# A change to a kernel

A Trainium2 kernel in raw Bass. Each change is traced through the code before it is run; then its result is given, and at the end why.

## The inputs

From the reference program:

~~~python
kernel_name = 'mk_audio_tower_d1_tok_audfeat512_r4_aff45f'
~~~

The reference program's inputs, by name, type and shape:

~~~text
x: float32 [32, 256, 64]
L0_tok_W: float32 [128, 320]
L0_tok_b: float32 [128]
L0_tok_gamma: float32 [128]
L0_tok_beta: float32 [128]
L0_attn_qkv_w: float32 [128, 384]
L0_attn_qkv_b: float32 [384]
L0_attn_rpb: float32 [16, 25]
L0_attn_proj_w: float32 [128, 128]
L0_attn_proj_b: float32 [128]
L0_ffn_Wg: float32 [128, 8]
L0_ffn_bg: float32 [8]
L0_ffn_W1: float32 [8, 128, 512]
L0_ffn_b1: float32 [8, 512]
L0_ffn_W2: float32 [8, 512, 128]
L0_ffn_b2: float32 [8, 128]
~~~

## The kernel

This version passes the check below. Parts that the changes do not touch are left out, as marked.

~~~python
import concourse.bass as bass
from concourse import mybir
from concourse.alu_op_type import AluOpType as ALU
from contextlib import ExitStack
F32 = mybir.dt.float32
F16 = mybir.dt.float16
I32 = mybir.dt.int32
ACT = mybir.ActivationFunctionType
AX = mybir.AxisListType
B, S, D = 32, 256, 64
TAPS = 5
L = S - TAPS + 1
C = 128
NTOK = B * L
# ... lines 15 to 17 left out
NE, FF = 8, 512
FC = FF // C
EPS = 1e-5
QSCALE = float(HD) ** -0.5
CB = 2
CT = CB * L
NC = B // CB
TT = 126
TPC = CT // TT
# ... lines 27 to 35 left out
TOP = 2
BLK = 384
SPT = BLK // 128
NB = (TOP * NTOK + NE * (BLK - 1)) // BLK
REGION = NTOK + BLK
META = 4
ROW = C + META
MAXB = -(-NTOK // BLK)
WBUF = 2
# ... lines 45 to 53 left out
ALONE = NC - 4
GATED = [(c, c + 1) for c in range(0, ALONE, 2)] + [(c,) for c in range(ALONE, NC)]
GATE_OF = {c: i for i, cs in enumerate(GATED) for c in cs}
ENDS_WITH = {cs[-1]: i for i, cs in enumerate(GATED)}
GTILES = 2 * TPC
# ... lines 59 to 64 stand in the diff
LATE = [c for c in range(NC) if STORE_AT[c] > NB + 2]
SCALED_AT = {(c, j): FETCH_AT[c] - 1 + c % 2 + j for c in range(NC) if c not in LATE for j in range(TOP)}
ADDED_AT = {cj: at + 1 for cj, at in SCALED_AT.items()}
ROUND_UP = 2.0 ** 23
def view(t, parts, offset, *dims, part0=0):
    row = 1
    for n in t.shape[1:]:
        row *= n
    return bass.AP(tensor=t[:].tensor, offset=offset + part0 * row, ap=[[row, parts], *[list(d) for d in dims]])
def tower(nc, x, tok_W, tok_b, tok_gamma, tok_beta, qkv_w, qkv_b, rpb, proj_w, proj_b,
          Wg, bg, W1, b1, W2, b2, out):
    ctx = ExitStack()
    with ctx:
        def sb(name, shape, dt=F32):
            return ctx.enter_context(nc.sbuf_tensor(name, shape, dt))
        def sem(name):
            return ctx.enter_context(nc.semaphore(name))
        ident = sb("ident", [128, 128])
# ... lines 83 to 103 left out
        before = sb("before", [TT, TT], F16)
        ones16 = sb("ones16", [TT, TT], F16)
        expert_rank = sb("expert_rank", [TT, NE])
        region = sb("region", [TT, NE])
        result_row = sb("result_row", [TT, TOP, NT], I32)
        pad = sb("pad", [128, SPT, ROW])
# ... lines 110 to 122 left out
        xnT = [sb(f"xnT{i}", [C, CT]) for i in range(2)]
        k = [sb(f"k{i}", [C, CB * LP]) for i in range(2)]
        v = [sb(f"v{i}", [C, CB * LP]) for i in range(2)]
        q_copy = sb("q_copy", [C, CT])
# ... lines 127 to 149 left out
        pool_mem = sb("pool_mem", [128, 4 * SPT * ROW + 2 * BLK + 2 * SPT * C])
# ... lines 151 to 161 left out
        idx = [sb(f"idx{i}", [TT, TOP, GTILES], I32) for i in range(4)]
        gm = sb("gm", [TT, GTILES])
        gs = sb("gs", [TT, GTILES])
        chosen = sb("chosen", [TT, GTILES, NE], F16)
# ... lines 166 to 172 stand in the diff
        tb_m = sb("tb_m", [SEGS, 2])
# ... lines 174 to 187 stand in the diff
        halves1 = view(qk[1], C, 0, [1, NW // 2]).bitcast(F16)
# ... lines 189 to 201 stand in the diff
        results = nc.dram_tensor("results", (TOP * NTOK, C), F32, kind="Internal").ap()
        w_halves = nc.dram_tensor("w_halves", (4, C, NE, FF), F16, kind="Internal").ap()
        banks = ctx.enter_context(nc.psum_tensor("banks", [128, 8 * 512], F32))
        bank = [banks[:, 512 * i:512 * i + 512] for i in range(8)]
        def by_key(first, parts=128):
            return view(banks, parts, 512 * first, [JS, KS], [1, SUB])
# ... lines 208 to 259 left out
        s_gconst = sem("s_gconst")
# ... lines 261 to 276 left out
        s_slot = sem("s_slot")
        s_meta = sem("s_meta")
# ... lines 279 to 284 stand in the diff
        s_whi = sem("s_whi")
        s_wlo = sem("s_wlo")
        s_wst = [sem(f"s_wst{i}") for i in range(WBUF)]
        s_whalves = sem("s_whalves")
        s_xb = [sem(f"s_xb{i}") for i in range(4)]
        s_row = [sem(f"s_row{i}") for i in range(2)]
        s_xbT = sem("s_xbT")
        s_xh = sem("s_xh")
        s_xl = sem("s_xl")
        s_ids = sem("s_ids")
# ... lines 295 to 309 left out
        def wait(eng, semaphore, value):
            if isinstance(value, int) and value <= 0:
                return
            eng.wait_ge(semaphore, value)
# ... lines 314 to 318 left out
        def over_blocks(engine, body):
            for b in range(-3, NB + 3):
                body(b, b % 8, lambda d: 0 <= b + d < NB)
        def sent(b):
            return 16 * SPT * (b // 4 + 1)
        def wait_alone(eng, semaphore, value):
            wait(eng, semaphore, value)
            if not isinstance(value, int):
                eng.sem_inc(s_passed, 1)
# ... lines 328 to 334 stand in the diff
                eng.wait_ge(s_scat[g % 4], ROUTES * (g // 4))
        def group_sent(eng, i):
            for c in GATED[i]:
                eng.wait_ge(s_scat[c % 4], ROUTES * (c // 4 + 1))
        def add_step(eng, c, b, i, semaphore, done):
            if i == 2:
                eng.wait_ge(semaphore, done + 2)
# ... lines 342 to 348 left out
        def tiles_of(i):
            return TPC * len(GATED[i])
        def tile_rows(t, c):
            return t[0:TT, bass.ds(c * TPC, TPC), :]
        def chan_cols(c):
            return chan[:, bass.ds(c * CT, CT)]
        x_flat = x.rearrange("b s d -> (b s) d")
# ... lines 356 to 362 stand in the diff
        ROUTES = 16 * TOP * TPC
        ACT_HI = (1, 2)
# ... lines 365 to 372 left out
        def _(sp):
            def load_x(c, buf, tiles=4):
                sp.dma_start(xin[buf][:, 0:tiles, :],
                             bass.AP(tensor=x.tensor, offset=c * CB * S * D, ap=[[D, 128], [128 * D, tiles], [1, 2 * D]])
                             ).then_inc(s_xin[buf], 16)
# ... lines 378 to 383 left out
            sp.dma_start(vec_nat[7:7 + NE * FC, :], b1.rearrange("e (i f) -> (e i) f", f=C)).then_inc(s_vecs, 16)
# ... lines 385 to 393 left out
            def load_weight(i):
                e, buf = i // 2, i % WBUF
                wait(sp, s_wlo, i - WBUF + 1)
                if i % 2:
                    sp.dma_start(wst[buf].rearrange("p (i c) -> p i c", i=FC),
                                 bass.AP(tensor=W2.tensor, offset=e * C * FF, ap=[[C, C], [C * C, FC], [1, C]])
                                 ).then_inc(s_wld[buf], 16)
                else:
                    sp.dma_start(wst[buf], bass.AP(tensor=W1.tensor, offset=e * C * FF, ap=[[FF, C], [1, FF]])
                                 ).then_inc(s_wld[buf], 16)
            def store_weight(i):
                e, buf = i // 2, i % WBUF
                sp.wait_ge(s_wlo, i + 1)
                for j, part in enumerate((wst_hi[buf], wst_lo[buf])):
                    sp.dma_start(bass.AP(tensor=w_halves.tensor, offset=(2 * (i % 2) + j) * C * NE * FF + e * FF,
                                         ap=[[NE * FF, C], [1, FF]]), part).then_inc(s_wst[buf], 16)
            for i in range(WBUF):
                load_weight(i)
            for c in range(4, NC):
                sp.wait_ge(s_xTp, c - 3)
                if c == NC - 1:
                    row = B * S - 128
                    sp.dma_start(xin[c % 4][0:127, 3, :],
                                 bass.AP(tensor=x.tensor, offset=row * D, ap=[[D, 127], [1, 2 * D]])).then_inc(s_xtail, 16)
# ... lines 418 to 429 left out
            for buf in range(WBUF):
                sp.wait_ge(s_wst[buf], 32 * NC // WBUF)
            sp.dma_start(halves0[:, :].rearrange("c (h n) -> c h n", h=3),
                         w_halves[0:3].rearrange("h c e f -> c h (e f)")).then_inc(s_whalves, 16)
            sp.dma_start(halves1[:, :], w_halves[3].rearrange("c e f -> c (e f)")).then_inc(s_whalves, 16)
# ... lines 435 to 459 stand in the diff
                    sp.wait_ge(s_ysc[b % 4], sent(b))
                wait(sp, s_acc, c - 3)
                for j in range(TOP):
                    sp.dma_start(comb[u][:, j, :].rearrange("p (t c) -> p t c", t=TPC),
                                 results[bass.ds(c * CT + j * NTOK, CT), :].rearrange("(t p) c -> p t c", p=TT)
# ... lines 465 to 485 left out
        def _(pool):
            pool.memset(ident[:, :], 0.0).then_inc(s_const, 1)
# ... lines 488 to 503 left out
            G.iota(expert_rank[:, :], pattern=[[-1, NE]], base=NE, channel_multiplier=0,
                   allow_small_or_imprecise_dtypes=True).then_inc(s_gconst, 1)
            G.iota(region[:, :], pattern=[[REGION, NE]], base=0, channel_multiplier=0,
                   allow_small_or_imprecise_dtypes=True).then_inc(s_gconst, 1)
            G.iota(tb_expert[:, :], pattern=[[0, NGR], [1, NE]], base=-NE, channel_multiplier=0,
                   allow_small_or_imprecise_dtypes=True).then_inc(s_gconst, 1)
            G.iota(tb_id[:, :], pattern=[[1, NB]], base=0, channel_multiplier=0,
                   allow_small_or_imprecise_dtypes=True).then_inc(s_gconst, 1)
            G.iota(result_row[:, :, :], pattern=[[NTOK, TOP], [TT, NT]], base=0, channel_multiplier=1
                   ).then_inc(s_gconst, 1)
            G.memset(eps_c[:, :], EPS).then_inc(s_gconst, 1)
            G.memset(add_rows[:, :], 0.0).then_inc(s_gconst, 1)
            G.memset(ones16[:, :], 1.0).then_inc(s_gconst, 1)
            G.memset(before[:, :], 1.0).then_inc(s_gconst, 1)
            G.memset(counted[:, :, :], 0.0).then_inc(s_gconst, 1)
            G.memset(tb_upto[:, :], 1.0).then_inc(s_gconst, 1)
            G.memset(pad[:, :, :], 0.0).then_inc(s_gconst, 1)
            for j in range(TOP):
                for i in range(4):
                    G.memset(xrow[j][i][:, :, C:ROW], 0.0).then_inc(s_gconst, 1)
            pool.wait_ge(s_gconst, N_GCONST - 5)
            pool.affine_select(out=add_rows[:, :], in_=add_rows[:, :], compare_op=ALU.not_equal, fill=PSCALE,
                               base=0, pattern=[[-1, TT]], channel_multiplier=1).then_inc(s_gconst, 1)
            pool.wait_ge(s_gconst, N_GCONST - 4)
            pool.affine_select(out=add_rows[:, :], in_=add_rows[:, :], compare_op=ALU.is_ge, fill=PSCALE,
                               base=TT - 1, pattern=[[0, TT]], channel_multiplier=-1).then_inc(s_gconst, 1)
            pool.wait_ge(s_gconst, N_GCONST - 3)
            G.iota(pad[:, :, C:C + 1].bitcast(I32), pattern=[[0, SPT], [0, 1]], base=TOP * NTOK, channel_multiplier=0
                   ).then_inc(s_gconst, 1)
            pool.affine_select(out=before[:, :], in_=before[:, :], compare_op=ALU.is_ge, fill=0.0, base=-1,
                               pattern=[[1, TT]], channel_multiplier=-1).then_inc(s_gconst, 1)
            pool.affine_select(out=tb_upto[:, :], in_=tb_upto[:, :], compare_op=ALU.is_ge, fill=0.0, base=0,
                               pattern=[[1, SEGS]], channel_multiplier=-1).then_inc(s_gconst, 1)
            pool.wait_ge(s_gconst, N_GCONST)
            def split_weight(i):
                buf = i % WBUF
                pool.wait_ge(s_wld[buf], 16 * (i // WBUF + 1))
                G.tensor_scalar(wst[buf], wst[buf], WSCALE, None, ALU.mult).then_inc(s_wscaled, 1)
                pool.wait_ge(s_wscaled, i + 1)
                wait(pool, s_wst[buf], 32 * (i // WBUF))
                G.tensor_copy(wst_hi[buf], wst[buf]).then_inc(s_whi, 1)
                pool.wait_ge(s_whi, i + 1)
                G.tensor_tensor(wst_lo[buf], wst[buf], wst_hi[buf], ALU.subtract).then_inc(s_wlo, 1)
            for i in range(NC):
                split_weight(i)
            def send(g):
                buf = g % 4
# ... lines 551 to 555 left out
                i = GATE_OF[g]
                at = TPC * (g - GATED[i][0])
                pool.wait_ge(s_slot, SLS * i + SLS)
                pool.wait_ge(s_rows, g + 1)
                for j in range(TOP):
                    for t in range(TPC):
# ... lines 562 to 567 stand in the diff
                    for i in range(ADDS):
                        add_step(pool, c, b, i, s_add, added_by_pool(c, b) - ADDS).then_inc(s_add, 1)
            def last_products(c, par):
# ... lines 571 to 573 left out
                for b in range(CB):
                    ins = G.tensor_tensor(view(qk[par], C, CT * (KS - JP) + L * b, [CT, JP], [1, L]),
                                          view(q_copy, C, L * b, [0, JP], [1, L]),
                                          view(k[par], C, LP * b + KS - JP, [1, JP], [1, L]), ALU.mult)
                ins.then_inc(s_qk_last, 1)
            def attention(c, par, inside):
# ... lines 580 to 582 left out
                    last_products(c + 2, par)
                if inside(-3) and c - 3 < ALONE:
# ... lines 585 to 591 stand in the diff
                    for k in range(SPT):
                        pool.indirect_dma_start(
                            out=results, out_offset=bass.IndirectOffsetOnAxis(ap=ids[(u - 2) % 4][:, k:k + 1], axis=0),
                            in_=ys[(u - 2) % 4][:, k, :], in_offset=None,
# ... lines 596 to 598 left out
        def _(pe):
# ... lines 600 to 603 left out
            nc.tensor.transpose(bank[7][0:64, 256:384], w_nat[:, 256:320], ident[:, :]).then_inc(s_wT, 1)
# ... lines 605 to 609 left out
            def conv(c, par):
# ... lines 611 to 613 left out
                xh, xl = (x[par][:, :].rearrange("p (b s) -> p b s", b=CB) for x in (xT_hi, xT_lo))
# ... lines 615 to 623 left out
            for c in range(1, 4):
# ... lines 625 to 629 left out
                if c == 1:
                    pe.wait_ge(s_vecs, 96)
                    nc.tensor.transpose(bank[6][:, 0:7 + NE * FC], vec_nat[:, :],
                                        ident[0:7 + NE * FC, 0:7 + NE * FC]).then_inc(s_cols, 1)
# ... lines 634 to 669 left out
            def scores(n):
# ... lines 671 to 673 left out
                wait(pe, s_slot, SLS * (sum(cs[-1] <= n - 3 for cs in GATED) - 1) + 1)
# ... lines 675 to 687 left out
            def spread(c, between):
# ... lines 689 to 703 left out
                for g in range(NG):
                    if g > 1:
# ... lines 706 to 714 stand in the diff
                        pe.wait_ge(s_add_dve, added_by_dve(c, b))
                    for t in range(2 * b, 2 * b + 2):
                        dst = bank[6][0:TT, C * t:C * t + C]
                        for j in SUMS:
                            nc.tensor.matmul(dst, pv[:, CT * j + TT * t:CT * j + TT * t + TT], proj_sb[:, :],
# ... lines 720 to 725 stand in the diff
                    pe.wait_ge(s_xnT, min(g + 5, NC))
                    wait(pe, s_lgb, g)
                for t in tiles:
                    ins = nc.tensor.transpose(bank[0][:, TT * t:TT * t + TT], xrow[0][g % 4][:, t, 0:C],
                                              ident[0:TT, 0:TT])
# ... lines 731 to 738 left out
            def ranks(i, first):
                n = tiles_of(i)
                r = bank[3][0:TT, RANKS:RANKS + n * NE].rearrange("p (t e) -> p t e", t=n)
                if first:
                    pe.wait_ge(s_g, GS * i + GS)
                    wait(pe, s_slot, SLS * i)
                    pe.wait_ge(s_sc, SMS * min(GATED[i][-1] + 3, NC))
# ... lines 746 to 748 left out
                if not first:
                    nc.tensor.matmul(r, ones16[:, :], view(counted, TT, NE * i, [0, n], [1, NE]), start=False, stop=True
                                     ).then_inc(s_rank, 1)
            def attention(c, par, inside):
                def between(g):
                    if g == 1 and inside(2):
                        queries(c + 2)
                    if g < TPC and inside(3) and c + 3 > 1:
# ... lines 757 to 762 stand in the diff
                    spread(c, between)
                else:
# ... lines 765 to 787 left out
            pe.wait_ge(s_const, 8)
            pe.wait_ge(s_pbias, 16)
# ... lines 790 to 813 stand in the diff
                for t in range(SPT):
                    ins = nc.tensor.transpose(bank[4][:, 128 * t:128 * t + 128], xb[buf][:, t, 0:C], ident[:, :])
                ins.then_inc(s_xbT, 1)
# ... lines 817 to 822 stand in the diff
                    dst = bank[i][:, 0:BLK]
                    nc.tensor.matmul(dst, hi, xh[par][:, :], start=True, stop=False)
                    nc.tensor.matmul(dst, hi, xl[par][:, :], start=False, stop=False)
                    nc.tensor.matmul(dst, lo, xh[par][:, :], start=False, stop=True
                                     ).then_inc(s_h, 1)
            def outer(b, par, e):
                pe.wait_ge(s_split, FC * b + FC)
                wait(pe, s_ev, b - 1)
                for t in range(SPT):
                    for i in range(FC):
                        of_expert = (slice(None), bass.ds(e, 1), slice(C * i, C * i + C))
                        hi, lo = (w[of_expert].rearrange("p a c -> p (a c)") for w in (w2_hi, w2_lo))
# ... lines 835 to 840 left out
                        ins = nc.tensor.matmul(dst, act_lo[par][:, a:a + 128], hi,
                                               start=False, stop=(i == FC - 1))
                ins.then_inc(s_y, 1)
            def expert_of(b):
                return nc.tensor.value_load(tab_e[0:1, bass.ds(b, 1)], min_val=0, max_val=NE - 1)
            held = {}
            def experts(b, u, inside):
# ... lines 848 to 858 stand in the diff
            act.wait_ge(s_wT, 1)
            nc.scalar.activation(w_tap[:, 0:2, :].rearrange("p a o -> p (a o)"), bank[7][:, 0:256], ACT.Copy,
# ... lines 861 to 872 left out
            for c in range(1, 4):
                keep_frames(c, c % 2)
                if c == 1:
                    act.wait_ge(s_cols, 1)
                    nc.scalar.copy(cols[:, 0:7 + NE * FC], bank[6][:, 0:7 + NE * FC]).then_inc(s_cols, 1)
# ... lines 878 to 958 left out
            def copy_queries(n):
                act.wait_ge(s_q, n + 1)
                wait(act, s_qk_last, n)
                nc.scalar.copy(q_copy[:, :], bank[1][:, 0:CT]).then_inc(s_q_copy, 1)
# ... lines 963 to 1026 left out
            keep_transposed(1)
            deviations(1, slice(LN_FIRST, NT))
            nc.scalar.preload_act_table_set("natural_log_exp_and_others")
# ... lines 1030 to 1038 stand in the diff
                    wait(act, s_h, FC * b)
# ... lines 1040 to 1045 stand in the diff
                        if i == ACT_HI[0]:
                            wait(act, s_y, b - 1)
                        act.wait_ge(s_h, FC * b + i + 1)
                        nc.scalar.activation(act32[u % 2][:, BLK * i:BLK * i + BLK], bank[i][:, 0:BLK],
                                             ACT.Gelu_apprx_tanh, bias=b1_c[:, bass.ds(e * FC + i, 1)],
                                             scale=1.0 / (XSCALE * WSCALE)).then_inc(s_gelu, 1)
                        if i - 1 in ACT_HI:
                            take = i - 1
                            act.wait_ge(s_gelu, FC * b + take + 1)
# ... lines 1055 to 1073 left out
        def _(dve):
# ... lines 1075 to 1080 left out
            V.tensor_tensor(w_tap_lo[:, :, :], w_tap[:, :, :], w_tap_hi[:, :, :], ALU.subtract).then_inc(s_wtap, 1)
            def lower_frames(c, par):
                wait(dve, s_conv, c - 1)
                dve.wait_ge(s_xT, c + 1)
                V.scalar_tensor_tensor(xT_lo[par][:, :], bank[par][:, :], XSCALE, xT_hi[par][:, :], ALU.mult,
                                       ALU.subtract).then_inc(s_xTlo, 1)
            for c in range(3):
                lower_frames(c, c % 2)
            def stats(c):
                dve.wait_ge(s_relu, c + 1)
                V.bn_stats(bn_st[:, bass.ds(c, 1), :].rearrange("p a s -> p (a s)"), chan_cols(c)).then_inc(s_bnst, 1)
# ... lines 1092 to 1106 left out
            V.tensor_copy(ident16[:, :], ident[:, :]).then_inc(s_bias_half, 1)
            dve.wait_ge(s_bias_half, 2 * HALF + 2)
            V.tensor_tensor(bias_lo[:, :, :], bias[:, :, :], bias_hi[:, :, :], ALU.subtract).then_inc(s_bias_half, 1)
# ... lines 1110 to 1217 left out
            def residual_shift(c):
                dve.wait_ge(s_grstd, c + 1)
                wait(dve, s_rows, c - 1)
                V.scalar_tensor_tensor(gnmr[c % 2][:, :], gmv[c % 2][:, :, 0], -1.0, grstd[c % 2][:, :], ALU.mult, ALU.mult
                                       ).then_inc(s_gnmr, 1)
# ... lines 1223 to 1229 left out
            def gate_less_max(i):
                n = tiles_of(i)
                dve.wait_ge(s_lgb, GATED[i][-1] + 1)
                V.tensor_reduce(gm[:, 0:n], lg[:, 0:n, :], AX.X, ALU.max).then_inc(s_g, 1)
                dve.wait_ge(s_g, GS * i + 1)
                V.tensor_tensor(lg[:, 0:n, :], lg[:, 0:n, :], per_tile(gm, n), ALU.subtract).then_inc(s_g, 1)
            def gate_sum(i):
                n = tiles_of(i)
                dve.wait_ge(s_gexp, i + 1)
                V.tensor_reduce(gs[:, 0:n], pr[:, 0:n, :], AX.X, ALU.add).then_inc(s_g, 1)
# ... lines 1240 to 1243 left out
            def gate_probabilities(i):
                n = tiles_of(i)
                dve.wait_ge(s_g, GS * i + 4)
                V.tensor_tensor(pr[:, 0:n, :], pr[:, 0:n, :], per_tile(gm, n), ALU.mult).then_inc(s_g, 1)
                dve.wait_ge(s_g, GS * i + 5)
            def gate_pick(group, j, i):
# ... lines 1250 to 1254 left out
                done = GS * group + 4 + 5 * j
# ... lines 1256 to 1259 left out
                else:
                    dve.wait_ge(s_g, done + i)
# ... lines 1262 to 1279 left out
            def slot_step(group, i):
                n = tiles_of(group)
                if i == 0:
                    dve.wait_ge(s_rank, group + 1)
                    V.tensor_tensor(slot[:, 0:n, :],
                                    bank[3][0:TT, RANKS:RANKS + n * NE].rearrange("p (t e) -> p t e", t=n),
                                    view(region, TT, 0, [0, n], [1, NE]), ALU.add).then_inc(s_slot, 1)
                elif i == 1:
                    dve.wait_ge(s_slot, SLS * group + 1)
                    V.tensor_tensor(hit[:, :, 0:n, :].rearrange("p j t e -> p j (t e)"),
                                    hot[:, :, 0:n, :].rearrange("p j t e -> p j (t e)"),
                                    view(slot, TT, 0, [0, TOP], [1, n * NE]), ALU.mult).then_inc(s_slot, 1)
                elif i == 2:
                    with nc.allow_low_precision(reason="counts up to 256 are exact in float16"):
                        V.tensor_reduce(fresh[:, :], view(chosen, TT, 0, [1, NE], [NE, n]), AX.X, ALU.add
                                        ).then_inc(s_slot, 1)
                elif i == 3:
                    dve.wait_ge(s_slot, SLS * group + 2)
                    V.tensor_reduce(pos[:, :, 0:n], hit[:, :, 0:n, :], AX.X, ALU.add).then_inc(s_slot, 1)
                elif i == 4:
                    dve.wait_ge(s_slot, SLS * group + 3)
                    V.tensor_tensor(counted[:, group + 1, :], counted[:, group, :], fresh[:, :], ALU.add
                                    ).then_inc(s_slot, 1)
                elif i == 5:
                    dve.wait_ge(s_slot, SLS * group + 4)
# ... lines 1305 to 1310 stand in the diff
                        for i in ((0,), (1,), (2, 3), (4, 5))[g - 4]:
                            slot_step(ENDS_WITH[c - 2], i)
                if inside(0):
                    weigh(c, par, slots_between)
                    add_up(c)
# ... lines 1316 to 1321 stand in the diff
                    softmax_less_max(c + 1)
                if inside(2):
# ... lines 1324 to 1331 left out
                if gated is not None:
                    gate_sum(gated)
                    gate_reciprocal(gated)
# ... lines 1335 to 1384 stand in the diff
                    dve.wait_ge(s_ysc[b % 4], sent(b - 4))
                V.scalar_tensor_tensor(
                    ys[b % 4][:, :, :], bank[5 + par][:, 0:BLK].rearrange("p (k c) -> p k c", k=SPT),
                    1.0 / (HSCALE * WSCALE), view(b2_sb, 128, e * C, [0, SPT], [1, C]), ALU.mult, ALU.add
                    ).then_inc(s_ev, 1)
            def result_rows(b, buf):
                if b >= 4:
                    dve.wait_ge(s_ysc[buf], sent(b - 4))
                V.tensor_copy(ids[buf][:, :], xb[buf][:, :, C:C + 1].bitcast(I32).rearrange("p k a -> p (k a)")
                              ).then_inc(s_ids, 1)
            def lower_input(b, par):
                dve.wait_ge(s_xh, b + 1)
                V.scalar_tensor_tensor(xl[par][:, :], bank[4][:, 0:BLK], XSCALE, xh[par][:, :], ALU.mult,
                                       ALU.subtract).then_inc(s_xl, 1)
            def upper(b, par, i):
                dve.wait_ge(s_gelu, FC * b + i + 1)
                V.tensor_scalar(act_hi[par][:, BLK * i:BLK * i + BLK], act32[par][:, BLK * i:BLK * i + BLK], HSCALE,
                                None, ALU.mult).then_inc(s_hi32, 1)
# ... lines 1403 to 1410 left out
            def add_result(c, j):
# ... lines 1412 to 1414 left out
                    dve.wait_ge(s_sum, c + 1)
                V.tensor_tensor(rows, rows, comb[c % 4][:, j, :].rearrange("p (t c) -> p t c", t=TPC), ALU.add
# ... lines 1417 to 1422 stand in the diff
                    result_rows(b, u % 4)
                    for (c, j), at in ADDED_AT.items():
# ... lines 1425 to 1431 left out
                if inside(0):
                    lower(b, u % 2, 1)
# ... lines 1434 to 1439 stand in the diff
                rows = tile_rows(tokens, c)
                done = LATE[0] + 2 * i
                dve.wait_ge(s_comb[c % 4], 32 * (c // 4) + 32)
                V.tensor_tensor(second, second, view(weight, TT, NT + c * TPC, [1, TPC], [0, C]), ALU.mult
                                ).then_inc(s_sum, 1)
                dve.wait_ge(s_sum, done + 1)
                V.tensor_tensor(rows, rows, second, ALU.add).then_inc(s_sum, 1)
                dve.wait_ge(s_first, TOP * LATE[0] + i + 1)
                dve.wait_ge(s_sum, done + 2)
                V.tensor_tensor(rows, rows, first, ALU.add).then_inc(s_acc, 1)
# ... lines 1450 to 1467 left out
~~~

## The check

Each version is built for the chip and then run in the instruction-level simulator with its race detector on. The run must end, and the outputs must be finite and agree with the reference within bounds. A version can fail by a data race, a semaphore race, a deadlock, NaN or inf, wrong values, a read of memory that it has not written, or a refusal by the build. The simulator fills memory that was never written with NaN and refuses most reads of bytes that still belong to an earlier tile.

## Change 1, to the kernel above

~~~diff
--- before.py
+++ after.py
@@ -59,6 +59,9 @@
 POOL_ADDS = {c: (0, 1) for c in range(NC)} | {NC - 2: (0,), NC - 1: ()}
 NGR = len(GATED)
 SEGS = NGR * NE
+EARLY = 8
+KNOWN = GATE_OF[NC - 3] + 1
+LEVELS = (NC - 5, NC - 4, NC - 3)
 NEEDED = [(TOP * CT * (GATED[GATE_OF[c]][-1] + 1) + NE * (BLK - 1)) // BLK for c in range(NC)]
 FETCH_AT = [n + 6 + c % 2 for c, n in enumerate(NEEDED)]
 STORE_AT = [FETCH_AT[c] + 5 + c % 2 for c in range(NC)]
@@ -166,7 +169,6 @@
         counted = sb("counted", [TT, NGR + 1, NE], F16)
         fresh = sb("fresh", [TT, NE], F16)
         weight = sb("weight", [TT, TOP, NT])
-        tb_n = sb("tb_n", [TT, NE])
         tb_id = sb("tb_id", [SEGS, NB])
         tb_upto = sb("tb_upto", [SEGS, SEGS])
         tb_expert = sb("tb_expert", [1, SEGS])
@@ -174,14 +176,17 @@
         tb_new = sb("tb_new", [SEGS, 1])
         tb_end = sb("tb_end", [SEGS, 1])
         tb_start = sb("tb_start", [SEGS, 1])
-        tb_vals = sb("tb_vals", [SEGS, 3])
+        tb_vals = sb("tb_vals", [SEGS, 6])
+        tb_full = sb("tb_full", [SEGS, len(LEVELS)])
+        tb_late = sb("tb_late", [1, len(LEVELS), EARLY])
+        tb_need = sb("tb_need", [1, EARLY])
         tb_has = sb("tb_has", [SEGS, NB])
         tb_e = sb("tb_e", [1, NB])
         tb_u = sb("tb_u", [1, NB])
         tab_e = sb("tab_e", [1, NB], I32)
-        tab_row = sb("tab_row", [1, NB], I32)
+        tab_row = sb("tab_row", [1, NB, 2], I32)
         gelu_table = sb("gelu_table", [1, 1])
-        first_row = [sb(f"first_row{i}", [1, 1], I32) for i in range(2)]
+        first_row = [sb(f"first_row{i}", [1, 2], I32) for i in range(2)]
         tab_pad = sb("tab_pad", [1, NE], I32)
         NW = NE * FF
         halves0 = view(qk[0], C, 0, [1, 3 * NW // 2]).bitcast(F16)
@@ -189,13 +194,12 @@
         w1_hi, w1_lo, w2_hi, w2_lo = (h.rearrange("c (e f) -> c e f", e=NE) for h in (
             halves0[:, 0:NW], halves0[:, NW:2 * NW], halves0[:, 2 * NW:3 * NW], halves1))
         xb = [view(pool_mem, 128, i * SPT * ROW, [ROW, SPT], [1, ROW]) for i in range(4)]
-        xh, xl = ([view(pool_mem, C, 4 * SPT * ROW + (2 * h + i) * BLK // 2, [1, BLK // 2]).bitcast(F16) for i in range(2)]
-                  for h in range(2))
+        xh, xl = ([view(t, C, i * BLK // 2, [1, BLK // 2]).bitcast(F16) for i in range(2)] for t in (q_copy, xnT[0]))
         FB = FC * BLK
         act32 = [view(chan, C, i * FB, [1, FB]) for i in range(2)]
         act_hi = [view(chan, C, 2 * FB + i * FB, [1, FB // 2]).bitcast(F16) for i in range(2)]
         act_lo = [view(chan, C, 2 * FB + i * FB + FB // 2, [1, FB // 2]).bitcast(F16) for i in range(2)]
-        ys = [view(pool_mem, 128, 4 * SPT * ROW + 2 * BLK + i * SPT * C, [C, SPT], [1, C]) for i in range(2)] + \
+        ys = [view(t, 128, 0, [C, SPT], [1, C]) for t in (k[0], v[0])] + \
              [view(bias, 128, i * SPT * C, [C, SPT], [1, C]) for i in range(2)]
         comb = [view(qk[1], TT, NW // 2 + i * TOP * TPC * C, [TPC * C, TOP], [1, TPC * C]) for i in range(4)]
         slots = nc.dram_tensor("slots", (NE * REGION + BLK, ROW), F32, kind="Internal").ap()
@@ -279,6 +283,8 @@
         s_scat = [sem(f"s_scat{i}") for i in range(4)]
         s_total = sem("s_total")
         s_table = sem("s_table")
+        s_tab_pad = sem("s_tab_pad")
+        s_level = sem("s_level")
         s_pads = sem("s_pads")
         s_wld = [sem(f"s_wld{i}") for i in range(WBUF)]
         s_wscaled = sem("s_wscaled")
@@ -328,7 +334,7 @@
         def pad_regions(engine, experts):
             for e in experts:
                 row = engine.value_load(tab_pad[0:1, e:e + 1], min_val=0, max_val=NE * REGION - BLK)
-                engine.dma_start(slots[bass.ds(row, BLK), :].rearrange("(k p) c -> p k c", p=128), pad[:, :, :]
+                engine.dma_start(slots[bass.ds(row, BLK), :].rearrange("(p k) c -> p k c", p=128), pad[:, :, :]
                                  ).then_inc(s_pads, 16)
         def earlier_sent(eng, g):
             if g >= 4:
@@ -356,7 +362,8 @@
         out_flat = out.rearrange("b t c -> (b t) c")
         N_PAR = 5
         N_GCONST = 25
-        TABLE_NEW, TABLE_HAS, TABLE = 6, 12, 18
+        EARLY_NEW, EARLY_HAS, TABLE_EARLY = 8, 14, 22
+        REST_NEW, REST_HAS, TABLE = 5, 10, 22 + 15
         RANKS = 320
         GS = 15
         SLS = 6
@@ -435,25 +442,27 @@
             sp.wait_ge(s_gconst, N_GCONST)
             sp.dma_start(slots[NE * REGION:NE * REGION + BLK, :].rearrange("(k p) c -> p k c", p=128), pad[:, :, :]
                          ).then_inc(s_pads, 16)
-            sp.wait_ge(s_table, TABLE)
-            pad_regions(nc.sync, range(NE // 2))
+            sp.wait_ge(s_table, TABLE_EARLY)
             def load_block(b, u, inside):
                 if inside(3):
-                    sp.dma_start(first_row[(u + 3) % 2][:, :], tab_row[0:1, bass.ds(b + 3, 1)]
-                                 ).then_inc(s_row[(u + 3) % 2], 16)
+                    n = b + 3
+                    if n == EARLY:
+                        sp.wait_ge(s_table, TABLE)
+                    width = 2 if n < EARLY else 1
+                    sp.dma_start(first_row[n % 2][:, 0:width], tab_row[0:1, n, 0:width]).then_inc(s_row[n % 2], 16)
                 if inside(2):
-                    buf = (u + 2) % 4
-                    n = b + 2 - u % 2
-                    wait_alone(sp, s_row[u % 2], 8 * n + 16)
-                    row = nc.sync.value_load(first_row[u % 2][0:1, 0:1], min_val=0, max_val=NE * REGION)
-                    if isinstance(b, int) and b == -2:
-                        for i in range(4):
-                            sp.wait_ge(s_scat[i], ROUTES * NC // 4)
-                        sp.wait_ge(s_pads, 16 * (NE + 1))
-                    wait(sp, s_xbT, b - 1)
-                    wait(sp, s_ids, b - 1)
-                    sp.dma_start(xb[buf][:, :, :], slots[bass.ds(row, BLK), :].rearrange("(k p) c -> p k c", p=128)
-                                 ).then_inc(s_xb[buf], 16)
+                    n = b + 2
+                    sp.wait_ge(s_row[n % 2], 16 * (n // 2) + 16)
+                    row = nc.sync.value_load(first_row[n % 2][0:1, 0:1], min_val=0, max_val=NE * REGION)
+                    if n < EARLY:
+                        level = nc.sync.value_load(first_row[n % 2][0:1, 1:2], min_val=1, max_val=len(LEVELS) + 1)
+                        wait_alone(sp, s_level, level)
+                    elif n == EARLY:
+                        sp.wait_ge(s_level, len(LEVELS) + 1)
+                    wait(sp, s_xbT, n - 3)
+                    wait(sp, s_ids, n - 3)
+                    sp.dma_start(xb[n % 4][:, :, :], slots[bass.ds(row, BLK), :].rearrange("(k p) c -> p k c", p=128)
+                                 ).then_inc(s_xb[n % 4], 16)
             def fetch(c):
                 u, n = c % 4, min(NEEDED[c], NB)
                 for b in range(n - 4, n):
@@ -562,6 +571,10 @@
                         pool.indirect_dma_start(
                             out=slots, out_offset=bass.IndirectOffsetOnAxis(ap=idx[i % 4][:, j, at + t:at + t + 1], axis=0),
                             in_=xrow[j][buf][:, t, :], in_offset=None).then_inc(s_scat[buf], 16)
+            def landed(last):
+                for i in range(4):
+                    pool.wait_ge(s_scat[i], ROUTES * ((last - i) // 4 + 1))
+                pool.sem_inc(s_level, 1)
             def add_up(c):
                 for b in POOL_ADDS[c]:
                     pool.wait_ge(s_pv, NG * c + SPB * (b + 1))
@@ -585,7 +598,13 @@
                     send(c - 3)
                 if inside(-2) and c - 2 >= ALONE:
                     send(c - 2)
+                    if c - 3 in LEVELS:
+                        landed(c - 3)
             over_chunks(attention)
+            pool.wait_ge(s_tab_pad, 1)
+            pad_regions(nc.gpsimd, range(NE))
+            pool.wait_ge(s_pads, 16 * (NE + 1))
+            landed(NC - 1)
             def experts(b, u, inside):
                 if inside(-2):
                     wait_alone(pool, s_ev, b - 1)
@@ -706,9 +725,49 @@
                         upper_half(g)
                     half(g, p_lo, False).then_inc(s_px, 1)
                     between(g)
+            def table_counts(groups):
+                n = NE * groups
+                pe.wait_ge(s_slot, SLS * groups)
+                if groups == NGR:
+                    pe.wait_ge(s_table, TABLE_EARLY)
+                    pe.wait_ge(s_tab_pad, 1)
+                for col, upto in enumerate((1, 0)):
+                    nc.tensor.matmul(bank[7][0:n, col:col + 1],
+                                     counted[:, upto:upto + groups, :].rearrange("p i e -> p (i e)"), ones16[:, 0:1],
+                                     start=True, stop=True)
+                if groups == KNOWN:
+                    for i, c in enumerate(LEVELS):
+                        nc.tensor.matmul(bank[7][0:n, 4 + i:5 + i],
+                                         view(counted, TT, NE * (GATE_OF[c] + 1), [0, groups], [1, NE]), ones16[:, 0:1],
+                                         start=True, stop=True)
+                nc.tensor.matmul(bank[7][0:n, 2:3], tb_expert[:, 0:n], ident[0:1, 0:1], start=True, stop=True
+                                 ).then_inc(s_total, 1)
+            def table_ends(groups, done):
+                n = NE * groups
+                pe.wait_ge(s_table, done)
+                nc.tensor.matmul(bank[7][0:n, 3:4], tb_upto[0:n, 0:n], tb_new[0:n, :], start=True, stop=True
+                                 ).then_inc(s_total, 1)
+            def table_rows(groups, done):
+                n = NE * groups
+                lo, hi = (0, EARLY) if groups == KNOWN else (EARLY, NB)
+                pe.wait_ge(s_table, done)
+                for j in range(6 if groups == KNOWN else 3):
+                    ins = nc.tensor.matmul(bank[7][0:1, 64 * (j + 1) + lo:64 * (j + 1) + hi], tb_vals[0:n, j:j + 1],
+                                           tb_has[0:n, lo:hi], start=True, stop=True)
+                ins.then_inc(s_total, 1)
+            def totals(i):
+                t = bank[7][0:TT, NE:2 * NE]
+                nc.tensor.matmul(t, ones16[:, :], counted[:, i, :], start=True, stop=False)
+                for a in range(TPC):
+                    ins = nc.tensor.matmul(t, ones16[:, :], chosen[:, a, :], start=False, stop=(a == TPC - 1))
+                ins.then_inc(s_total, 1)
             def project(c):
                 pe.wait_ge(s_pv, NG * c + NG)
+                if c == NC - 1:
+                    table_counts(KNOWN)
                 for b in range(CB):
+                    if c == NC - 1 and b == 1:
+                        table_ends(KNOWN, EARLY_NEW)
                     if b in POOL_ADDS[c]:
                         pe.wait_ge(s_add, added_by_pool(c, b))
                     else:
@@ -720,6 +779,8 @@
                                              start=(j == SUMS[0]), stop=False)
                         ins = nc.tensor.matmul(dst, add_rows[:, :], tokens[:, c * TPC + t, :], start=False, stop=True)
                     ins.then_inc(s_proj, 1)
+                if c == NC - 1:
+                    table_rows(KNOWN, EARLY_HAS)
             def gate_transposes(g, tiles):
                 if tiles[0] == 0:
                     pe.wait_ge(s_xrow, g + 1)
@@ -757,6 +818,8 @@
                         transposes(c + 3, (g,))
                     if g in (2, 3) and c - 2 in ENDS_WITH:
                         ranks(ENDS_WITH[c - 2], g == 2)
+                    if g == 3 and c - 2 == NC - 1:
+                        totals(NGR - 1)
                     if g > 4 and inside(-1):
                         gate_transposes(c - 1, ((0,), (1,), (2, 3))[g - 5])
                 if inside(0):
@@ -790,24 +853,8 @@
             pe.wait_ge(s_bias_half, 2 * HALF + 3)
             pe.wait_ge(s_gconst, N_GCONST)
             over_chunks(attention)
-            pe.wait_ge(s_slot, SLS * len(GATED))
-            for col, upto in enumerate((1, 0)):
-                nc.tensor.matmul(bank[3][0:SEGS, col:col + 1],
-                                 counted[:, upto:upto + NGR, :].rearrange("p i e -> p (i e)"), ones16[:, 0:1],
-                                 start=True, stop=True)
-            nc.tensor.matmul(bank[3][0:SEGS, 2:3], tb_expert[:, :], ident[0:1, 0:1], start=True, stop=True)
-            nc.tensor.matmul(bank[3][0:TT, NE:2 * NE], ones16[:, :], counted[:, NGR, :], start=True, stop=True
-                             ).then_inc(s_total, 1)
-            pe.wait_ge(s_table, TABLE_NEW)
-            nc.tensor.matmul(bank[3][0:SEGS, 3:4], tb_upto[:, :], tb_new[:, :], start=True, stop=True
-                             ).then_inc(s_total, 1)
-            pe.wait_ge(s_table, TABLE_HAS)
-            for j in range(3):
-                ins = nc.tensor.matmul(bank[3][0:1, 64 * (j + 1):64 * (j + 1) + NB], tb_vals[:, j:j + 1], tb_has[:, :],
-                                       start=True, stop=True)
-            ins.then_inc(s_total, 1)
             pe.wait_ge(s_whalves, 32)
-            pe.wait_ge(s_table, TABLE)
+            pe.wait_ge(s_table, TABLE_EARLY)
             def block_transposes(b, buf):
                 pe.wait_ge(s_xb[buf], 4 * (b - buf) + 16)
                 wait(pe, s_xl, b)
@@ -817,6 +864,8 @@
             def inner(b, par, e):
                 pe.wait_ge(s_xl, b + 1)
                 for i in range(FC):
+                    if b == 0 and i == FC - 1:
+                        pe.wait_ge(s_slot, SLS * (NGR - 1) + 1)
                     wait(pe, s_gelu, FC * (b - 1) + i + 1)
                     of_expert = (slice(None), bass.ds(e, 1), slice(C * i, C * i + C))
                     hi, lo = (w[of_expert].rearrange("p a c -> p (a c)") for w in (w1_hi, w1_lo))
@@ -848,11 +897,19 @@
                 if inside(1):
                     block_transposes(b + 1, (u + 1) % 4)
                 if inside(0):
+                    if b == EARLY:
+                        pe.wait_ge(s_table, TABLE)
                     held["inner"] = expert_of(b)
                     inner(b, u % 2, held["inner"])
                 if inside(-1):
                     outer(b - 1, (u - 1) % 2, held["outer"])
                 held["outer"] = held.get("inner")
+                if b == 0:
+                    table_counts(NGR)
+                elif b == 1:
+                    table_ends(NGR, TABLE_EARLY + REST_NEW)
+                elif b == 2:
+                    table_rows(NGR, TABLE_EARLY + REST_HAS)
             over_blocks(nc.tensor, experts)
         @block.scalar
         def _(act):
@@ -1030,9 +1087,7 @@
             act.wait_ge(s_gconst, N_GCONST)
             over_chunks(attention)
             nc.scalar.activation(gelu_table[:, :], ident[0:1, 0:1], ACT.Gelu_apprx_tanh)
-            act.wait_ge(s_gconst, N_GCONST)
-            act.wait_ge(s_table, TABLE)
-            pad_regions(nc.scalar, range(NE // 2, NE))
+            act.wait_ge(s_table, TABLE_EARLY)
             def experts(b, u, inside):
                 if inside(1):
                     act.wait_ge(s_xbT, b + 2)
@@ -1040,6 +1095,8 @@
                     nc.scalar.activation(xh[(u + 1) % 2][:, :], bank[4][:, 0:BLK], ACT.Copy, scale=XSCALE
                                          ).then_inc(s_xh, 1)
                 if inside(0):
+                    if b == EARLY:
+                        act.wait_ge(s_table, TABLE)
                     e = nc.scalar.value_load(tab_e[0:1, bass.ds(b, 1)], min_val=0, max_val=NE - 1)
                     wait(act, s_split, FC * (b - 1))
                     for i in range(FC):
@@ -1305,6 +1362,55 @@
                     if group >= 4:
                         group_sent(dve, group - 4)
                     V.tensor_copy(idx[group % 4][:, :, 0:n], pos[:, :, 0:n]).then_inc(s_slot, 1)
+            n = [0]
+            def step(ins):
+                n[0] += 1
+                ins.then_inc(s_table, 1)
+                dve.wait_ge(s_table, n[0])
+            def table_new(groups, total):
+                r = slice(0, NE * groups)
+                dve.wait_ge(s_total, total)
+                step(V.tensor_scalar(tb_m[r, :], bank[7][r, 0:2], 1.0 / BLK, (BLK / 2 - 0.25) / BLK, ALU.mult, ALU.add))
+                step(V.tensor_scalar(tb_m[r, :], tb_m[r, :], ROUND_UP, None, ALU.add))
+                step(V.tensor_scalar(tb_m[r, :], tb_m[r, :], ROUND_UP, None, ALU.subtract))
+                step(V.tensor_copy(tb_vals[r, 0:1], bank[7][r, 2:3]))
+                if groups == KNOWN:
+                    step(V.tensor_scalar(tb_full[r, :], bank[7][r, 4:4 + len(LEVELS)], 1.0 / BLK,
+                                         -(BLK / 2 - 0.25) / BLK, ALU.mult, ALU.add))
+                    step(V.tensor_scalar(tb_full[r, :], tb_full[r, :], ROUND_UP, None, ALU.add))
+                    step(V.tensor_scalar(tb_vals[r, 3:6], tb_full[r, :], ROUND_UP, None, ALU.subtract))
+                step(V.tensor_tensor(tb_new[r, :], tb_m[r, 0:1], tb_m[r, 1:2], ALU.subtract))
+            def table_has(groups, total):
+                r = slice(0, NE * groups)
+                lo, hi = (0, EARLY) if groups == KNOWN else (EARLY, NB)
+                dve.wait_ge(s_total, total)
+                step(V.tensor_copy(tb_end[r, :], bank[7][r, 3:4]))
+                step(V.tensor_tensor(tb_start[r, :], tb_end[r, :], tb_new[r, :], ALU.subtract))
+                step(V.tensor_tensor(tb_vals[r, 1:2], tb_m[r, 1:2], tb_start[r, :], ALU.subtract))
+                if groups == KNOWN:
+                    step(V.memset(tb_vals[:, 2:3], 1.0))
+                step(V.tensor_scalar(tb_has[r, lo:hi], tb_id[r, lo:hi], tb_start[r, 0:1], None, ALU.is_ge))
+                step(V.scalar_tensor_tensor(tb_has[r, lo:hi], tb_id[r, lo:hi], tb_end[r, 0:1], tb_has[r, lo:hi],
+                                            ALU.is_lt, ALU.mult))
+            def table_blocks(groups, total):
+                lo, hi = (0, EARLY) if groups == KNOWN else (EARLY, NB)
+                dve.wait_ge(s_total, total)
+                experts_of, first_of, live = (bank[7][0:1, 64 * j + lo:64 * j + hi] for j in (1, 2, 3))
+                e, u = tb_e[0:1, lo:hi], tb_u[0:1, lo:hi]
+                step(V.tensor_scalar(tab_e[:, lo:hi], experts_of, float(NE), float(NE - 1), ALU.add, ALU.min))
+                step(V.tensor_scalar(e, experts_of, float(NE), float(REGION), ALU.add, ALU.mult))
+                step(V.tensor_tensor(u, live, tb_id[0:1, lo:hi], ALU.mult))
+                step(V.tensor_tensor(u, first_of, u, ALU.add))
+                if groups == KNOWN:
+                    step(V.tensor_tensor(tb_late[:, :, :], view(banks, 1, 512 * 7 + 64 * 4, [64, len(LEVELS)], [1, EARLY]),
+                                         view(tb_u, 1, 0, [0, len(LEVELS)], [1, EARLY]), ALU.is_le))
+                    step(V.tensor_reduce(tb_need[:, :], view(tb_late, 1, 0, [1, EARLY], [EARLY, len(LEVELS)]), AX.X,
+                                         ALU.add))
+                    step(V.tensor_scalar(view(tab_row, 1, 1, [2, EARLY]), tb_need[:, :], 1.0, None, ALU.add))
+                step(V.scalar_tensor_tensor(view(tab_row, 1, 2 * lo, [2, hi - lo]), u, float(BLK), e, ALU.mult, ALU.add))
+            def pad_rows():
+                dve.wait_ge(s_total, 4)
+                V.tensor_tensor(tab_pad[:, :], bank[7][0:1, NE:2 * NE], region[0:1, :], ALU.add).then_inc(s_tab_pad, 1)
             def attention(c, par, inside):
                 def slots_between(g):
                     if c - 2 in ENDS_WITH and 4 <= g:
@@ -1316,6 +1422,11 @@
                 elif c - 2 in ENDS_WITH:
                     for i in range(6):
                         slot_step(ENDS_WITH[c - 2], i)
+                    if c == NC:
+                        table_blocks(KNOWN, 3)
+                        assert n[0] == TABLE_EARLY
+                    elif c == NC + 1:
+                        pad_rows()
                 if inside(2):
                     products(c + 2, par, 0)
                 if inside(1):
@@ -1335,50 +1446,27 @@
                     gate_probabilities(gated)
                 if inside(1):
                     softmax_scale(c + 1)
+                if c == NC - 1:
+                    table_new(KNOWN, 1)
+                    assert n[0] == EARLY_NEW
+                    table_has(KNOWN, 2)
+                    assert n[0] == EARLY_HAS
                 if inside(0):
                     residual_stats(c)
                     residual_moments(c)
+                if c == NC - 1:
+                    residual_shift(c)
                 if gated is not None:
                     gate_pick_all(gated, 0)
                 if inside(1):
                     softmax_lower(c + 1)
                 if gated is not None:
                     gate_pick_all(gated, 1)
-                if inside(0):
+                if inside(0) and c < NC - 1:
                     residual_shift(c)
             dve.wait_ge(s_gconst, N_GCONST)
             factors(1, rest)
             over_chunks(attention)
-            n = [0]
-            def step(ins):
-                n[0] += 1
-                ins.then_inc(s_table, 1)
-                dve.wait_ge(s_table, n[0])
-            dve.wait_ge(s_total, 1)
-            step(V.tensor_scalar(tb_m[:, :], bank[3][0:SEGS, 0:2], 1.0 / BLK, (BLK / 2 - 0.25) / BLK, ALU.mult, ALU.add))
-            step(V.tensor_scalar(tb_m[:, :], tb_m[:, :], ROUND_UP, None, ALU.add))
-            step(V.tensor_scalar(tb_m[:, :], tb_m[:, :], ROUND_UP, None, ALU.subtract))
-            step(V.tensor_copy(tb_vals[:, 0:1], bank[3][0:SEGS, 2:3]))
-            step(V.tensor_copy(tb_n[:, :], bank[3][0:TT, NE:2 * NE]))
-            step(V.tensor_tensor(tb_new[:, :], tb_m[:, 0:1], tb_m[:, 1:2], ALU.subtract))
-            assert n[0] == TABLE_NEW
-            dve.wait_ge(s_total, 2)
-            step(V.tensor_copy(tb_end[:, :], bank[3][0:SEGS, 3:4]))
-            step(V.tensor_tensor(tb_start[:, :], tb_end[:, :], tb_new[:, :], ALU.subtract))
-            step(V.tensor_tensor(tb_vals[:, 1:2], tb_m[:, 1:2], tb_start[:, :], ALU.subtract))
-            step(V.memset(tb_vals[:, 2:3], 1.0))
-            step(V.tensor_scalar(tb_has[:, :], tb_id[:, :], tb_start[:, 0:1], None, ALU.is_ge))
-            step(V.scalar_tensor_tensor(tb_has[:, :], tb_id[:, :], tb_end[:, 0:1], tb_has[:, :], ALU.is_lt, ALU.mult))
-            assert n[0] == TABLE_HAS
-            dve.wait_ge(s_total, 3)
-            experts_of, first_of, live = (bank[3][0:1, 64 * j:64 * j + NB] for j in (1, 2, 3))
-            step(V.tensor_scalar(tab_e[:, :], experts_of, float(NE), float(NE - 1), ALU.add, ALU.min))
-            step(V.tensor_scalar(tb_e[:, :], experts_of, float(NE), float(REGION), ALU.add, ALU.mult))
-            step(V.tensor_tensor(tb_u[:, :], live, tb_id[0:1, :], ALU.mult))
-            step(V.tensor_tensor(tb_u[:, :], first_of, tb_u[:, :], ALU.add))
-            step(V.scalar_tensor_tensor(tab_row[:, :], tb_u[:, :], float(BLK), tb_e[:, :], ALU.mult, ALU.add))
-            step(V.tensor_tensor(tab_pad[:, :], tb_n[0:1, :], region[0:1, :], ALU.add))
-            assert n[0] == TABLE
             def evacuate(b, par, e):
                 dve.wait_ge(s_y, b + 1)
                 if b >= 4:
@@ -1417,6 +1505,8 @@
                                 ).then_inc((s_sum, s_acc)[j], 1)
             def experts(b, u, inside):
                 if inside(-2):
+                    if b - 2 == EARLY:
+                        dve.wait_ge(s_table, TABLE)
                     e = nc.vector.value_load(tab_e[0:1, bass.ds(b - 2, 1)], min_val=0, max_val=NE - 1)
                     evacuate(b - 2, u % 2, e)
                 if inside(0):
@@ -1434,6 +1524,15 @@
                     upper(b, u % 2, 3)
                     lower(b, u % 2, 2)
                     lower(b, u % 2, 3)
+                if b == 0:
+                    table_new(NGR, 5)
+                    assert n[0] == TABLE_EARLY + REST_NEW
+                elif b == 1:
+                    table_has(NGR, 6)
+                    assert n[0] == TABLE_EARLY + REST_HAS
+                elif b == 2:
+                    table_blocks(NGR, 7)
+                    assert n[0] == TABLE
             over_blocks(V, experts)
             for i, c in enumerate(LATE):
                 first, second = (comb[c % 4][:, j, :].rearrange("p (t c) -> p t c", t=TPC) for j in range(TOP))
~~~

### Trace

1. Hunks in order.
   - Constants EARLY=8, KNOWN, LEVELS.
   - `tb_n` goes. `tb_vals` widens to 6. `tb_full`, `tb_late`, `tb_need` are new. `tab_row` and `first_row` hold (row, level).
   - `xh`/`xl` move to `q_copy`/`xnT[0]`, and `ys[0:2]` to `k[0]`/`v[0]`.
   - New `s_tab_pad` and `s_level`.
   - The pad layout becomes `(p k)`, and SP's `load_block` is rewritten.
   - Pool gains `landed`, all the pads of `pad_regions` and the level increments.
   - PE's table matmuls move from bank 3 to bank 7 in two passes, plus `totals`.
   - ACT loses its pads. DVE's table runs in two passes, and `residual_shift(15)` moves earlier.

2. Constants: NC=16, TPC=4, NTOK=8064, NB=19192//384=49, REGION=8448. GATED has six pairs and four singles, so NGR=10 and SEGS=80. GATE_OF[13]=7, so KNOWN=8, and LEVELS=(11,12,13) map to groups 5, 6, 7.

3. Do the `s_table` counts agree?
   - `table_new(KNOWN)` makes 3+1+3+1=8 steps, which is EARLY_NEW. `table_has` adds 6, giving 14. `table_blocks` adds 4+3+1=8, giving 22.
   - The second pass adds 5, 5, 5, giving 27, 32, 37.
   - `s_total`: counts 1, ends 2, rows 3, totals 4, then 5, 6, 7, each matching its DVE wait. All asserts hold.

4. Can the c=15 exchange deadlock?
   - PE `project(15)` waits `s_pv`, then `s_slot` 48. Group 7's steps run inside DVE's `weigh(15)`, so 48 is reached.
   - DVE then waits total 1 and reaches 8. PE projects b=0, needing only `added_by_dve`, since POOL_ADDS[15] is empty and `add_up(15)` came earlier. It then does `table_ends`; DVE reaches 14; PE does `table_rows`.
   - No wait points backward.

5. Does `totals` at c=17 collide in bank 7 with DVE's `table_blocks(KNOWN)` at c=16, which follows slot steps reaching `s_slot` 54?
   - `s_slot` alone does not order it. `ranks(9, True)` also waits `s_g` 150, the gate picks for chunk 15.
   - The picks must precede c=17's slot steps and come after the `elif` block within an iteration. DVE therefore issues them after `table_blocks`, whose steps each wait for `s_table`.
   - The same waits make `counted[:, 9]` and `chosen` ready. The sum equals the old `counted[NGR]` total.

6. Bank 7 in the second pass: `table_counts(NGR)` waits `s_slot` 60, `s_table` 22 and `s_tab_pad` 1, so both earlier DVE readers are finished. Experts otherwise use banks 0-3, 4 and 5-6. Start flags clear bits, not data, by the Trainium skill's PSUM page, and the only accumulating group, `totals`, is uninterrupted. Whether unseen attention code also uses bank 7 is not printed; at c=15 `s_pv` already shows the spread consumed.

7. Bank 3: the removed `s_slot` wait protected DVE's read of ranks for group 9. `inner(0)` at i=3 waits `SLS * 9 + 1` = 55, which is exactly step 0 of group 9. Banks 0-2 were last read on the path to `s_g` 150. Closed.

8. Are the table values right?
   - Blocks are numbered by (group, expert), so the first 64 segments give a prefix of the final numbering. Fourteen chunks carry 14112 routes, at least 36 blocks, so blocks 0-7 are final.
   - Full count: count/384 − 0.5 + 0.25/384. At count 384k this is k−0.49935, rounding to k; at 384k−1 it is k−0.50195, giving k−1.
   - For small counts the sum falls just under 2^23, where spacing is 0.5, so −0.5 may result. The test `is_le` against u≥0 gives late either way.
   - Level outputs lie at columns 256, 320, 384, and the view `512 * 7 + 64 * 4` with step 64 reads them. One operand is in PSUM, the other in SBUF, which is legal.
   - `tab_row` gets odd words 1..15 for levels and even words for rows, ending at 96 of 98. For n≥8 only width 1 is read, so no unwritten word is touched.

9. Can `landed` be met by wrong increments?
   - At c=14 `send(12)` precedes `landed(11)`, which needs `s_scat[0]`≥384, while chunk 12 also increments `s_scat[0]`. Reuse of `xrow[..][0]` is guarded by `earlier_sent`, waiting 128*(12//4)=384 before chunk 12's rows exist, and `send` waits `s_rows`. Where `earlier_sent` is called is not printed; the reuse itself requires it.
   - `landed(12)` gives 512, 384, 384, 384; `landed(13)` gives 512, 512, 384, 384; `landed(15)` gives 512 each.
   - `s_level` is incremented by Pool alone, four times.

10. May SP read rows not yet written? Level 1 needs a block full by chunk 11, level 3 full by 13. Otherwise it is level 4, after `s_pads` 144 (SP 16, Pool 128) and `landed(15)`. For n=8 onward, SP waits 4. Pads cover only rows past the count, disjoint from full blocks. All pad rows hold identical contents, so `(p k)` changes nothing.

11. SP loop:
   - n=0 uses `s_row[0]` 16, n=2 uses 32, n=48 uses 400. The buffer for n was read at n−2 before its DMA is issued.
   - `xb` reuse: `s_xbT` and `s_ids` ≥ n−3 equal the old b−1.
   - At b=5 SP waits TABLE with loads through n=6 issued. PE needs only block 3 at b=2, so DVE reaches 37. PE, ACT and SP all wait TABLE at b=8. No cycle.

12. Aliases: `q_copy` holds 504 words, `xh` needs 384. `xnT[0]` is the same. `ys` needs 384 of at least 504 in `k[0]`, `v[0]`. Their last readers are attention work for chunks 14 and 15, before `s_pv` of chunk 15, which PE passes before the first `s_xbT`. `xb` in `pool_mem` is now loaded as early as `s_table` 22; the views on `pool_mem` stand in left-out lines. The moved `xh`, `xl` and `ys` shrink what is overlaid there. No printed line shows a live tenant.

13. `residual_shift(15)` earlier: it waits `s_grstd` 16, from moments just issued, and `s_rows` 14. Chunk 13's rows wait for `s_gnmr` 14, from `residual_shift(13)`, made at c=13. Whether ACT waits on group 8's picks before that rstd is in left-out lines; nothing printed shows it.

14. Second-pass rewrites of `tb_vals`, `tb_new` and `tb_has[8:]` follow `s_total` 5, after PE's KNOWN reads. `tab_e[8:]` is disjoint from columns read by other engines before they wait TABLE.

15. Weighing: no fault follows from printed lines. The riskiest new access is SP's early read of `slots` during scatters, closed by the per-block level and `landed`. The remaining risk lies in `pool_mem`, bank 7 and ACT order. The forecast is a pass.

Verdict before the run: it passes the check (chance of passing: 75 in 100).

### Result

The version was refused by the build.

~~~text
AssertionError: matmul: the stationary operand (lhsT) lowers to [[88, 126], [0, 8], [1, 8]], which must be a [K, M] pattern with exactly one free dimension (got 3 dims including the partition dim); slice or rearrange lhsT so its free dims merge (the compiler back end: "RHS AP can only have one free dimension")
  line 324, in over_chunks: body(c, c % 2, lambda d: 0 <= c + d < NC)
  line 835, in attention: project(c)
  line 767, in project: table_counts(KNOWN)
  line 740, in table_counts: nc.tensor.matmul(bank[7][0:n, 4 + i:5 + i],
~~~

## Trying a fix

The message refuses the stationary operand of the level matmuls in `table_counts(KNOWN)`: `[88, 126]` is the row of `counted`, (10 + 1) * 8, over TT partitions, and `[0, 8], [1, 8]` are eight repeats of eight experts. The change added that view as the second operand of `nc.tensor.matmul`. A step of 0 followed by a step of 1 cannot merge into one free dimension. The same repetition in `ranks` is legal, because there it is the moving operand. Each level needs 64 real adjacent columns. Swapping the operands would put the counts in one partition, while `tb_full` needs them down 64. So DVE has to write the repeats out once group 7 is counted, and PE has to wait for them. `k[0]` offers a place, likely free by then. The other new stationary operands have one free dimension.

~~~diff
--- before.py
+++ after.py
@@ -196,4 +196,5 @@
         xb = [view(pool_mem, 128, i * SPT * ROW, [ROW, SPT], [1, ROW]) for i in range(4)]
         xh, xl = ([view(t, C, i * BLK // 2, [1, BLK // 2]).bitcast(F16) for i in range(2)] for t in (q_copy, xnT[0]))
+        tb_level = view(k[0], TT, 0, [1, len(LEVELS) * KNOWN * NE // 2]).bitcast(F16)
         FB = FC * BLK
         act32 = [view(chan, C, i * FB, [1, FB]) for i in range(2)]
@@ -363,6 +364,6 @@
         N_PAR = 5
         N_GCONST = 25
-        EARLY_NEW, EARLY_HAS, TABLE_EARLY = 8, 14, 22
-        REST_NEW, REST_HAS, TABLE = 5, 10, 22 + 15
+        EARLY_NEW, EARLY_HAS, TABLE_EARLY = 11, 17, 25
+        REST_NEW, REST_HAS, TABLE = 5, 10, 25 + 15
         RANKS = 320
         GS = 15
@@ -737,7 +738,7 @@
                                      start=True, stop=True)
                 if groups == KNOWN:
-                    for i, c in enumerate(LEVELS):
-                        nc.tensor.matmul(bank[7][0:n, 4 + i:5 + i],
-                                         view(counted, TT, NE * (GATE_OF[c] + 1), [0, groups], [1, NE]), ones16[:, 0:1],
+                    pe.wait_ge(s_table, len(LEVELS))
+                    for i in range(len(LEVELS)):
+                        nc.tensor.matmul(bank[7][0:n, 4 + i:5 + i], tb_level[:, n * i:n * i + n], ones16[:, 0:1],
                                          start=True, stop=True)
                 nc.tensor.matmul(bank[7][0:n, 2:3], tb_expert[:, 0:n], ident[0:1, 0:1], start=True, stop=True
@@ -1368,4 +1369,10 @@
                 ins.then_inc(s_table, 1)
                 dve.wait_ge(s_table, n[0])
+            def table_levels():
+                m = KNOWN * NE
+                dve.wait_ge(s_slot, SLS * KNOWN)
+                for i, c in enumerate(LEVELS):
+                    step(V.tensor_copy(tb_level[:, m * i:m * i + m].rearrange("p (g e) -> p g e", g=KNOWN),
+                                       view(counted, TT, NE * (GATE_OF[c] + 1), [0, KNOWN], [1, NE])))
             def table_new(groups, total):
                 r = slice(0, NE * groups)
@@ -1419,4 +1426,6 @@
                 if inside(0):
                     weigh(c, par, slots_between)
+                    if c == NC - 1:
+                        table_levels()
                     add_up(c)
                 elif c - 2 in ENDS_WITH:
~~~

Each level matmul now takes 64 adjacent F16 columns. Three steps raise the early counts to 11, 17 and 25 and the last to 40, so the asserts hold. DVE copies after `weigh(15)`, which needs nothing from `project(15)`, so no cycle arises. The 96 words fit in `k[0]`, whose chunk 14 products precede the weighing, and `ys[0]` is written later. Left-out tenants of `k[0]`, bank 7 and `pool_mem`, never yet run, are the main risk. Chance of passing: 62 in 100.

The patched version stopped with an error in the simulator.

~~~text
RuntimeError: Attempt to update semaphore #182 s_pads in software dma but it must start at 0 and instead its value is 16
~~~

### A second try, on top of the first

The first try cured its fault: the build accepts the level matmuls. What shows now is a second fault of change 1, which the refusal hid. The message names `s_pads`: a software DMA must find its semaphore at 0 when it begins to use it, and found 16. That 16 is SP's one store of `pad` at `slots[NE * REGION:...]`, a hardware DMA. The eight stores of `pad_regions` used to come from SP and ACT; the change's `pad_regions(nc.gpsimd, range(NE))` issues them from Pool, so they are software DMAs on a semaphore that SP has already raised. Pool's pads need a semaphore of their own. Moving SP's store would serve too, but changes more. The count of 16 * 9 splits into 16 from SP and 128 from Pool, both awaited before `landed(NC - 1)`. The other DMA counts printed in the change keep one kind of issuer.

~~~diff
--- before.py
+++ after.py
@@ -286,4 +286,5 @@
         s_table = sem("s_table")
         s_tab_pad = sem("s_tab_pad")
+        s_region_pads = sem("s_region_pads")
         s_level = sem("s_level")
         s_pads = sem("s_pads")
@@ -337,5 +338,5 @@
                 row = engine.value_load(tab_pad[0:1, e:e + 1], min_val=0, max_val=NE * REGION - BLK)
                 engine.dma_start(slots[bass.ds(row, BLK), :].rearrange("(p k) c -> p k c", p=128), pad[:, :, :]
-                                 ).then_inc(s_pads, 16)
+                                 ).then_inc(s_region_pads, 16)
         def earlier_sent(eng, g):
             if g >= 4:
@@ -605,5 +606,6 @@
             pool.wait_ge(s_tab_pad, 1)
             pad_regions(nc.gpsimd, range(NE))
-            pool.wait_ge(s_pads, 16 * (NE + 1))
+            pool.wait_ge(s_pads, 16)
+            pool.wait_ge(s_region_pads, 16 * NE)
             landed(NC - 1)
             def experts(b, u, inside):
~~~

Only Pool's eight pads now raise `s_region_pads`, which starts at 0, and only SP's store raises `s_pads`. Pool awaits 16 and 128, the same nine stores as before, so level 4 keeps its meaning and no wait turns into a cycle. One more semaphore is taken; the message's number 182 suggests room under 256. What is left is the expert phase: SP's early reads of `slots`, the aliases in `pool_mem` and the second table pass in bank 7. Chance of passing: 72 in 100.

The patched version passed the check.

The run confirms that the build accepts the 64-column operands and that Pool's pads now complete on their own semaphore; the patched version was not run on a chip. Both faults are cured. The price is three DVE copies, each waited for, before PE's level matmuls. Try 1's "needs 64 real adjacent columns" is too strict: one uniform non-zero step would also be one free dimension. Its "DVE has to write the repeats out" is too strict as well: another engine that can copy within SBUF could write them. Its use of `k[0]` leans on left-out lines.

## Why change 1 failed

Two rules decide. The build's message gives the first: the stationary operand is `[K, M]` with exactly one free dimension, so two dims must merge, and dims with counts above 1 do so only when the outer step equals the inner count times the inner step. The old table matmuls met this with `counted[:, upto:upto + NGR, :]`, whose experts and groups lie one after another.

The second comes from the simulator: a software DMA must find its semaphore at 0 at its first use; the Trainium skill's page "DMA: Bandwidth & Descriptors" puts it more widely, that a DMA semaphore is dedicated and must be 0 at its first DMA use. By the same page, a DMA from Pool is generated by software and one from SP or ACT by hardware. Before the change `s_pads` was raised from SP and ACT alone, so no software DMA met the rule. After it, SP's store had already left a count of 16 there when Pool's first pad began, as the message shows.

On a chip. The build refuses this version, so no program exists and nothing reaches a chip.

The trace in hindsight. No step visited the failing operand. Step 8 checked where the level outputs land ("columns 256, 320, 384") and the PSUM operand that DVE reads, but never wrote out the lhsT of the matmul that fills `4 + i:5 + i`. Steps 4 and 6 treated `table_counts` only as waits and bank use. In `ranks` the like view is the third argument, the moving operand; in the new loop it is the second. That change of position was the visible sign.

Step 10 came close to the second fault. It counted "`s_pads` 144 (SP 16, Pool 128)", which has the right total and both issuers, but it did not ask whether a software DMA may join a semaphore that a hardware DMA has raised.

Step 15's "no fault follows from printed lines" is therefore false. The step counts for the version as written, the `landed` thresholds and the block count (19192 // 384 = 49) hold. Step 11 slips once: it says that PE, ACT and SP all wait TABLE at b=8, but SP waits it at n == EARLY, which is b=5, as the same step says earlier. Its finding of no cycle does not depend on that slip. The patched version ran to its end with the early loads, aliases and bank 7 passes that step 15 feared.

To carry over. When a change feeds a hand-built view to a matmul, write out its [step, count] dims and see which argument it is: as lhsT, the free dims must merge into one, even if the same view is accepted as the moving operand elsewhere. When a change moves a DMA to another engine, check who else raises its semaphore: a software DMA must find it at 0 at its first use.
